# A change to a kernel

A Trainium2 kernel in raw Bass. Each change is traced through the code before it is run; then its result is given, and at the end why.

## The inputs

From the reference program:

~~~python
kernel_name = 'mk_prb_d1_jaxref_r8_e23d6b'
~~~

The reference program's inputs, by name, type and shape:

~~~text
L0_attn_x: float32 [16, 256, 128]
L0_attn_w_q: float32 [128, 128]
L0_attn_s_q: float32 []
L0_attn_b_q: float32 [128]
L0_attn_w_k: float32 [128, 128]
L0_attn_s_k: float32 []
L0_attn_b_k: float32 [128]
L0_attn_w_v: float32 [128, 128]
L0_attn_s_v: float32 []
L0_attn_b_v: float32 [128]
L0_attn_w_o: float32 [128, 128]
L0_attn_s_o: float32 []
L0_attn_b_o: float32 [128]
L0_ffn_k0: bool [256, 512]
L0_ffn_k1: bool [512, 512]
L0_ffn_k2: bool [512, 128]
L0_ffn_s0: float32 []
L0_ffn_s1: float32 []
L0_ffn_s2: float32 []
~~~

## The kernel

This version passes the check below. Parts that the changes do not touch are left out, as marked.

~~~python
import itertools
from contextlib import ExitStack
import concourse.bass as bass
from concourse import mybir
BATCH, SEQ, HID = 16, 256, 128
HEADS, DH = 16, 8
HALF = HEADS // 2
FEAT = 512
P = 128
TT = SEQ // P
FB = FEAT // P
PARTS = 2
ROWS = DH * PARTS * PARTS
MROWS = ROWS + PARTS
TILE = P // 2
COLS = HALF * SEQ
QUARTER = HALF // 2
HROWS = PARTS * QUARTER * TT
GROUP = 4
GROUPS = HEADS // GROUP
VC = 32
# ... lines 22 to 28 left out
K_UP = 2.0 ** 14
SCORE_UP = 2.0 ** 28
# ... lines 31 to 36 stand in the diff
        "l0b": 1, "qk": 1, "l1b": 1,
        "max1": 2, "l2": 2, "v": 2, "xT": 2, "l1a": 2}
class Step:
    def __init__(self, first):
        self.first = first
    def has(self, lag):
        return 0 <= self.first - lag < BATCH
    def batch(self, lag):
        return self.first - lag
    def par(self, lag):
        return self.batch(lag) % 2
    def third(self, lag):
        return self.batch(lag) % 3
    def wait(self, eng, sem, per_batch, lag, k):
        v = per_batch * self.batch(lag) + k
        if v > 0:
            eng.wait_ge(sem, v)
    def wait_dma(self, eng, sems, lag, later=1):
# ... lines 55 to 62 stand in the diff
    ALU, ACT, AX = mybir.AluOpType, mybir.ActivationFunctionType, mybir.AxisListType
    q_scratch = nc.dram_tensor("q_scratch", (2 * DH, PARTS, HALF, SEQ), f16, kind="Internal").ap()
    k_scratch = nc.dram_tensor("k_scratch", (2 * DH, PARTS, HALF, SEQ), f16, kind="Internal").ap()
    with ExitStack() as ctx:
        def sb(name, shape, dt):
            return ctx.enter_context(nc.sbuf_tensor(name, shape, dt))
        def sem(name):
            return ctx.enter_context(nc.semaphore(name))
        w_sb = sb("w_sb", [P, 4, HID], f32)
        bqkv_sb = sb("bqkv_sb", [P, 3], f32)
        bo_sb = sb("bo_sb", [P, 1, HID], f32)
        sc_sb = sb("sc_sb", [P, 7], f32)
# ... lines 75 to 81 left out
        sc_down = sb("sc_down", [P, 3], f32)
        sgn = sb("sgn", [P, 8], f32)
        ffn_scale = sb("ffn_scale", [P, 1], f32)
        ident = sb("ident", [P, P], f32)
# ... lines 86 to 95 left out
        exp_scale = sb("exp_scale", [P, 1], f32)
# ... lines 97 to 105 left out
        xres = [sb(f"xres{n}", [P, TT, HID], f32) for n in range(2)]
        xT = [sb(f"xT{n}", [P, SEQ], f32) for n in range(2)]
# ... lines 108 to 113 left out
        neg_max = sb("neg_max", [P, 2, 2, QUARTER, TT], f32)
# ... lines 115 to 117 left out
        v_ext = [sb(f"v_ext{n}", [P, TT, HEADS, VC], f32) for n in range(2)]
        r0_hi = sb("r0_hi", [P, FB, SEQ], f16)
        r0_lo = sb("r0_lo", [P, FB, SEQ], f16)
        r1_hi = sb("r1_hi", [P, FB, SEQ], f16)
        r1_lo = sb("r1_lo", [P, FB, SEQ], f16)
        ffn = [sb(f"ffn{n}", [P, TT, HID], f32) for n in range(2)]
# ... lines 124 to 126 left out
        probs = [sb(f"probs{n}", [P, GROUP, TT, SEQ], f32) for n in range(GROUPS)]
        turned = sb("turned", [P, GROUPS, SEQ // TURN, VC], f32)
        rden = sb("rden", [P, GROUPS, SEQ // TURN], f32)
        ctxn = sb("ctxn", [P, SEQ // TURN, GROUPS, DH], f32)
        ctx_back = sb("ctx_back", [P, SEQ], f32)
        ctxT = sb("ctxT", [P, SEQ], f32)
        outs = [sb(f"outs{n}", [P, TT, HID], f32) for n in range(2)]
        def bank(name, count=1):
            return ctx.enter_context(nc.psum_tensor(name, [P, count * 2 * SEQ], f32))
# ... lines 136 to 146 stand in the diff
        bo_loaded = sem("bo_loaded")
        ffn_weights_loaded = sem("ffn_weights_loaded")
        x_loaded = [sem(f"x_loaded{n}") for n in range(2)]
        hi_stored = sem("hi_stored")
        lo_stored = sem("lo_stored")
        rows_loaded = sem("rows_loaded")
        max_rows_loaded = [sem(f"max_rows_loaded{n}") for n in range(2)]
        out_stored = [sem(f"out_stored{n}") for n in range(2)]
# ... lines 155 to 179 left out
        xres_ready = sem("xres_ready")
# ... lines 181 to 187 left out
        s_psum = sem("s_psum")
        max_ready = sem("max_ready")
        max_hi_ready = sem("max_hi_ready")
        max_parts_ready = sem("max_parts_ready")
        max_part_zeroed = sem("max_part_zeroed")
        maxT_psum = sem("maxT_psum")
        max_rows_ready = sem("max_rows_ready")
        v_psum = sem("v_psum")
        v_ready = sem("v_ready")
# ... lines 197 to 199 left out
        l1_psum = sem("l1_psum")
        r1_hi_ready = sem("r1_hi_ready")
        r1_ready = sem("r1_ready")
        l2_psum = sem("l2_psum")
        ffn_ready = sem("ffn_ready")
        y_ready = sem("y_ready")
# ... lines 206 to 213 stand in the diff
        o_psum = sem("o_psum")
        out_ready = sem("out_ready")
        N_ATTN_DMAS = 3
        N_FFN_DMAS = 3
# ... lines 218 to 223 stand in the diff
            engine.tensor_tensor(xT_lo[s.par(lag)][:, :], xT[s.par(lag)][:, :], xT_hi[s.par(lag)][:, :],
                                 ALU.subtract).then_inc(xT_split, 1)
        def split_qk(s, engine, eng, lag):
            s.wait(eng, hi_ready, 1, lag, 1)
            s.wait(eng, lo_stored, 16 * 2, lag + 1, 16 * 2)
            engine.tensor_tensor(qk_part[:, 1, :, :], qk[:, :, :], qk_part[:, 0, :, :], ALU.subtract
                                 ).then_inc(lo_ready, 1)
        def store_q(s, eng, part, ready, stored):
            s.wait(eng, ready, 1, -1, 1)
            eng.dma_start(q_scratch[:, part], qk_part[:, part, 0, :]).then_inc(stored, 16)
        def load_q_rows(s, eng, lag):
            s.wait(eng, hi_stored, 32, lag, 32)
            s.wait(eng, lo_stored, 32, lag, 32)
            for par in range(2):
                q_src = q_scratch[par * DH:(par + 1) * DH].rearrange("d (a x) e t -> (d a) x (e t)", x=1)
                eng.dma_start(q_rows[s.third(lag)][par * TILE:par * TILE + ROWS, :],
                              q_src.to_broadcast([DH * PARTS, PARTS, COLS])).then_inc(rows_loaded, 16)
        @block.sync
        def _(sp):
# ... lines 243 to 294 left out
            def load_k_rows(s, b, stored):
                s.wait(sp, stored, 32, -1, 32)
                for par in range(2):
                    first = par * TILE + b
                    k_src = k_scratch[par * DH:(par + 1) * DH, b:b + 1].rearrange("d x e t -> d x (e t)")
                    sp.dma_start(k_rows[s.third(-1)][first:first + ROWS - b:PARTS, :],
                                 k_src.to_broadcast([DH, PARTS, COLS])).then_inc(rows_loaded, 16)
            def store_max(s, lag, half):
                for par in range(2):
                    sp.dma_start(q_rows[s.third(lag)][par * TILE + ROWS:par * TILE + MROWS,
                                                    half * COLS // 2:(half + 1) * COLS // 2],
                                 max_rows[half][par * HROWS:(par + 1) * HROWS, :]).then_inc(max_rows_loaded[half], 16)
            def load_weights():
                u32 = mybir.dt.uint32
                for dst, src, loaded in (
                        (w_sb[:, :, :], w4, attn_weights_loaded),
                        (sc_sb[:, :], sc7.to_broadcast([P, 7]), attn_weights_loaded),
                        (bqkv_sb[:, :], bqkv, attn_weights_loaded),
                        (k0_sb[:, :, :].bitcast(u32), k0.rearrange("(a p) f -> p a f", p=P), ffn_weights_loaded),
                        (k1_sb[:, :, :].bitcast(u32), k1.rearrange("(a p) f -> p a f", p=P), ffn_weights_loaded),
# ... lines 315 to 321 stand in the diff
        def _(pool):
            def step(s):
                if s.has(0) and s.first != 0:
# ... lines 325 to 347 left out
                if s.first == -1:
                    for n in range(2):
                        nc.gpsimd.memset(max_part[n][:, :], 0.0).then_inc(max_part_zeroed, 1)
                    for n in range(2):
                        nc.gpsimd.memset(v_ext[n][:, :, :, :], 0.0).then_inc(v_zeroed, 1)
                    pool.wait_ge(v_zeroed, 2)
                    pool.wait_ge(max_part_zeroed, 2)
# ... lines 355 to 377 stand in the diff
                s.wait(pool, max_ready, HALF, lag, QUARTER * (half + 1))
                s.wait(pool, maxT_psum, 2, lag + 1, half + 1)
                nc.gpsimd.tensor_scalar(max_down[:, :, :], full.rearrange("p x h t -> p x (h t)"), 1.0 / MAX_UP, None,
                                        ALU.mult).then_inc(max_hi_ready, 1)
                nc.gpsimd.tensor_scalar(part[:, :, 0].rearrange("p x h t -> p x (h t)"),
                                        full.rearrange("p x h t -> p x (h t)"), 1.0 / MAX_UP, None, ALU.mult
                                        ).then_inc(max_hi_ready, 1)
                s.wait(pool, max_hi_ready, 4, lag, 2 * half + 2)
                nc.gpsimd.tensor_tensor(part[:, :, 1].rearrange("p x h t -> p x (h t)"), max_down[:, :, :],
                                        part[:, :, 0].rearrange("p x h t -> p x (h t)"), ALU.subtract
                                        ).then_inc(max_parts_ready, 1)
            def residual(s):
# ... lines 390 to 392 left out
                s.wait(pool, y_ready, 1, 2, 1)
                nc.gpsimd.tensor_tensor(xres[s.par(0)][:, :, :], xin[s.par(0)][:, :, :],
                                        bo_sb[:, :, :].to_broadcast([P, TT, HID]), ALU.add
                                        ).then_inc(xres_ready, 1)
# ... lines 397 to 399 left out
            nc.gpsimd.memset(ident[:, :], 0.0).then_inc(ident_zeroed, 1)
            nc.gpsimd.memset(ident16[:, :], 0.0).then_inc(ident_zeroed, 1)
            pool.wait_ge(ident_zeroed, 2)
            for m in (ident, ident16):
                nc.gpsimd.affine_select(out=m[:, :], in_=m[:, :], compare_op=ALU.not_equal, fill=1.0, base=0,
                                        pattern=[[-1, P]], channel_multiplier=1).then_inc(ident_ready, 1)
# ... lines 406 to 412 stand in the diff
                nc.scalar.activation(dst[:, 2 * k:2 * k + 2, :].rearrange("p m t -> p (m t)"), b[:, :],
                                     ACT.Relu).then_inc(ready, 1)
            def step(s):
                for j in range(HALF):
                    if s.has(2):
# ... lines 418 to 433 stand in the diff
                        relu_hi(0, psum("l0a"), r0_hi, r0_hi_ready)
# ... lines 435 to 445 stand in the diff
                    if j == 4 and s.has(-1):
                        s.wait(act, xT_psum, 1, -1, 1)
                        s.wait(act, v_psum, 1, 1, 1)
                        s.wait(act, l0_psum, 2, 1, 2)
                        for dst in (xT, xT_hi):
                            nc.scalar.activation(dst[s.par(-1)][:, :], psum("xT")[:, TT * HID:], ACT.Copy, scale=X_UP
                                                 ).then_inc(xT_copied, 1)
# ... lines 453 to 473 stand in the diff
                        s.wait(act, qk_psum, 1, -1, 1)
                        s.wait(act, lo_ready, 1, 0, 1)
                        for n in range(2):
                            nc.scalar.activation(qk[:, n, :], psum("qk")[:, n * SEQ:(n + 1) * SEQ], ACT.Identity,
                                                 scale=rows_scale[:, n:n + 1], bias=rows_bias[:, n:n + 1]
# ... lines 479 to 484 left out
                    if j == 7 and s.has(0):
                        s.wait(act, l1_psum, 2, 0, 1)
                        s.wait(act, l2_psum, 1, 1, 1)
                        relu_hi(0, psum("l1a"), r1_hi, r1_hi_ready)
            def second_layer_weights(half):
                act.wait_ge(signs_ready, 1)
                act.wait_ge(ffn_weights_loaded, 16 * N_FFN_DMAS)
                blocks = slice(half * FB // 2, (half + 1) * FB // 2)
# ... lines 493 to 509 stand in the diff
                s.wait_dma(dve, x_loaded, -1)
                for t in range(TT):
                    nc.vector.bn_stats(stats[:, t, :], xin[s.par(-1)][:, t, :]).then_inc(ln_step, 1)
            def relu_lo(k, b, hi, lo, ready):
                nc.vector.scalar_tensor_tensor(
                    out=lo[:, 2 * k:2 * k + 2, :].rearrange("p m t -> p (m t)"), in0=b[:, :], scalar=0.0,
                    in1=hi[:, 2 * k:2 * k + 2, :].rearrange("p m t -> p (m t)"),
                    op0=ALU.max, op1=ALU.subtract).then_inc(ready, 1)
            def step(s):
                if s.first == -1:
# ... lines 520 to 523 left out
                    for tt in range(TT):
                        last = nc.vector.tensor_scalar(xn[:, tt, :], xin[0][:, tt, :], meanvar[:, tt, 0:1],
                                                       rstd[:, tt:tt + 1], ALU.subtract, ALU.mult)
                    last.then_inc(xn_ready, 1)
# ... lines 528 to 531 left out
                for j in range(HALF):
                    if s.has(1):
# ... lines 534 to 542 stand in the diff
                        s.wait(dve, r1_hi_ready, 2, 1, 2)
                        s.wait(dve, l2_psum, 1, 2, 1)
                        relu_lo(1, psum("l1b"), r1_hi, r1_lo, r1_ready)
                    if j == 1 and s.has(-1) and s.first != -1:
                        moments(s)
# ... lines 548 to 565 stand in the diff
                    if j == 4 and s.first == 0:
                        third_layer_weights()
# ... lines 568 to 580 stand in the diff
                        s.wait(dve, lo_ready, 1, 0, 1)
                        nc.vector.tensor_copy(qk_part[:, 0, :, :], qk[:, :, :]).then_inc(hi_ready, 1)
                    if j == 7 and s.first == -1:
                        split_qk(s, nc.vector, dve, -1)
                    if j == 7 and s.has(0):
                        s.wait(dve, r1_hi_ready, 2, 0, 1)
                        s.wait(dve, l2_psum, 1, 1, 1)
                        relu_lo(0, psum("l1a"), r1_hi, r1_lo, r1_ready)
            def moments(s):
                s.wait(dve, xn_ready, 1, 0, 1)
                s.wait(dve, ln_step, TT, -1, TT)
                for tt in range(TT):
# ... lines 593 to 601 stand in the diff
                nc.vector.tensor_scalar(sc_down[:, :], sc_sb[:, 0:3], 1.0 / X_UP, None, ALU.mult
# ... lines 603 to 610 left out
                nc.vector.tensor_scalar(sgn[:, 6:7], sgn[:, 1:2], -W1_DOWN, None, ALU.mult).then_inc(signs_ready, 1)
                nc.vector.tensor_tensor(sgn[:, 2:4], sgn[:, 0:2], s01, ALU.mult).then_inc(setup_step, 1)
            def first_layer_weights():
# ... lines 614 to 617 left out
                nc.vector.tensor_scalar(w0[:, :], w0d[:, :], sgn[:, 4:5], None, ALU.mult).then_inc(w0_ready, 1)
            def row_scales():
# ... lines 620 to 652 left out
                nc.vector.reciprocal(most_qk[:, :], score_up[:, :]).then_inc(bound_step, 1)
                dve.wait_ge(bound_step, 11)
                nc.vector.tensor_tensor(up[:, 0:1], up[:, 0:1], most_qk[:, :], ALU.mult).then_inc(bound_step, 1)
# ... lines 656 to 660 left out
            def third_layer_weights():
                nc.vector.scalar_tensor_tensor(out=ffn_scale[:, :], in0=sgn[:, 2:3], scalar=FFN_SCALE,
                                               in1=sgn[:, 3:4], op0=ALU.mult, op1=ALU.mult).then_inc(setup_step, 1)
                nc.vector.tensor_scalar(w2[:, :, :], k2_sb[:, :, :], 2.0, -1.0, ALU.mult, ALU.add)
# ... lines 665 to 671 stand in the diff
            USERS = [("max1", 2, max_rows_ready, 2, 2), ("l0a", 0, r0_ready, 2, 1), ("l2", 1, ffn_ready, 1, 1),
                     ("l0b", 0, r0_ready, 2, 2), ("v", 1, v_ready, 1, 1), ("xT", -1, xT_copied, 2, 2),
                     ("max0", 1, max_rows_ready, 2, 1), ("qk", -1, qk_scaled, 2, 2), ("o", 3, out_ready, 1, 1),
                     ("l1a", 0, r1_ready, 2, 1), ("l1b", 0, r1_ready, 2, 2)]
            def take_bank(s, name):
                users = [u for u in USERS if WORK[u[0]] == WORK[name]]
                at = [u[0] for u in users].index(name)
                for back in range(1, len(users) + 1):
                    _, lag, done, per_batch, k = users[(at - back) % len(users)]
                    lag += 1 if back > at else 0
                    if s.has(lag):
                        s.wait(pe, done, per_batch, lag, k)
                        break
                return psum(name)
            def rows_of(rows, n, head, lines):
# ... lines 687 to 702 stand in the diff
                        c = (TT * par + kt) * SEQ
                        last = mm(dst[:, c:c + SEQ], k[:, kt * P:(kt + 1) * P], q, start=True, stop=True)
                last.then_inc(st_psum, 1)
            def scores_for_max(s, j):
                if j == 0:
# ... lines 708 to 714 stand in the diff
                        c = (TT * par + qt) * SEQ
                        last = mm(dst[:, c:c + SEQ], q[:, qt * P:(qt + 1) * P], k, start=True, stop=True)
                last.then_inc(s_psum, 1)
            def context(s, lag, half):
                s.wait(pe, probs_ready, HALF, lag, QUARTER * (half + 1))
# ... lines 720 to 735 stand in the diff
                    c = (2 * k + m) * P
                    for n, part in enumerate((xT_hi, xT_lo)):
                        last = mm(b[:, m * SEQ:(m + 1) * SEQ], w0[:, c:c + P], part[s.par(0)][:, :],
                                  start=n == 0, stop=n == 1)
                last.then_inc(l0_psum, 1)
            def layer1_block(b, m):
                for kk in range(FB):
                    for n, part in enumerate((r0_hi, r0_lo)):
                        last = mm(b[:, (m % 2) * SEQ:(m % 2 + 1) * SEQ], w1[:, kk, m * P:(m + 1) * P],
                                  part[:, kk, :], start=kk == n == 0, stop=kk == FB - 1 and n == 1)
                return last
            def layer2_tile(b, t):
                for kk in range(FB):
                    for n, part in enumerate((r1_hi, r1_lo)):
# ... lines 750 to 758 stand in the diff
                        pe.wait_ge(ones_loaded, 96)
                    if s.has(1):
                        scores_for_max(s, j)
# ... lines 762 to 768 stand in the diff
                        if s.first == 0:
                            pe.wait_ge(w0_ready, 1)
                        s.wait(pe, xT_split, 1, 0, 1)
                        layer0(s, 0, take_bank(s, "l0a"))
# ... lines 773 to 790 stand in the diff
                        for tt in range(TT):
                            c = (TT + tt) * P
                            last = nc.tensor.transpose(b[:, c:c + P], xn[:, tt, :], ident[:, :])
                        last.then_inc(xT_psum, 1)
                    if j == 3 and s.first == -1:
                        pe.wait_ge(most_ready, 1)
                        mm(work[0][:, 2:3], ones_f32[:, :], most_qk[:, :], start=True, stop=True
                           ).then_inc(most_psum, 1)
                        keep_warm(WARM_QK)
# ... lines 800 to 806 stand in the diff
                        for n in range(2):
                            last = mm(b[:, n * SEQ:(n + 1) * SEQ], w_sb[:, n, :], xT[s.par(-1)][:, :],
# ... lines 809 to 820 stand in the diff
                        s.wait(pe, r0_ready, 2, 0, 2)
                        if s.has(1):
                            s.wait(pe, v_ready, 1, 1, 1)
                        layer1_block(take_bank(s, "l1a"), 0)
                    if j == 7 and s.has(0):
                        layer1_block(psum("l1a"), 1).then_inc(l1_psum, 1)
# ... lines 827 to 837 left out
            pe.wait_ge(ones_ready, 3)
# ... lines 839 to 845 stand in the diff
    import numpy as np
# ... lines 847 to 856 left out
    arrays = {
        "x": np.asarray(L0_attn_x),
        "w4": w4,
        "bqkv": np.stack([by_parity_dim_head(L0_attn_b_q), by_parity_dim_head(L0_attn_b_k), by_tile_group(L0_attn_b_v)],
                         axis=1),
# ... lines 862 to 876 left out
~~~

## The check

Each version is built for the chip and then run in the instruction-level simulator with its race detector on. The run must end, and the outputs must be finite and agree with the reference within bounds. A version can fail by a data race, a semaphore race, a deadlock, NaN or inf, wrong values, a read of memory that it has not written, or a refusal by the build. The simulator fills memory that was never written with NaN and refuses most reads of bytes that still belong to an earlier tile.

## Change 1, to the kernel above

~~~diff
--- before.py
+++ after.py
@@ -31,6 +31,7 @@
 MAX_UP = 2.0 ** 14
 FFN_SCALE = 2.0 * 2.0 * 2.0 / (X_UP * W0_DOWN * W1_DOWN)
 FIRST_STEP, LAST_STEP = -2, BATCH + 3
+LAST_STEADY = BATCH - 1
 WARM_START, WARM_QK, WARM_ROWS = 16, 6, 4
 TURN = 32
 WORK = {"l0a": 0, "max0": 0, "o": 0,
@@ -55,8 +56,8 @@
         v = 16 * (self.batch(lag) // 2 + later)
         if v > 0:
             eng.wait_ge(sems[self.par(lag)], v)
-def run_steps(eng, step):
-    for i in range(FIRST_STEP, LAST_STEP + 1):
+def run_steps(step, last):
+    for i in range(FIRST_STEP, last + 1):
         step(Step(i))
 def build(nc, x, w4, bqkv, bo, sc7, k0, k1, k2, out):
     f32, bf16, f16, u8 = mybir.dt.float32, mybir.dt.bfloat16, mybir.dt.float16, mybir.dt.uint8
@@ -136,11 +137,14 @@
         s_pair = bank("s_pair", 2)
         st_pair = bank("st_pair", 2)
         ctx_bank = bank("ctx_bank")
-        work = [bank(f"work{n}") for n in range(3)]
+        work_pair = bank("work_pair", 2)
+        work = [work_pair[:, 0:2 * SEQ], work_pair[:, 2 * SEQ:], bank("work2")]
         def max_pairs(b):
             return [st_pair, s_pair] if b == 0 else [s_pair]
-        def exp_pairs(b):
-            return [st_pair, s_pair] if b == BATCH - 1 else [st_pair]
+        def last_max_pair(j):
+            return [s_pair, st_pair, s_pair, st_pair, work_pair, s_pair, st_pair, work_pair][j]
+        def last_exp_pair(n):
+            return st_pair if n == 0 else [s_pair, st_pair, work_pair][(n - 1) % 3]
         def psum(name):
             return work[WORK[name]]
         attn_weights_loaded = sem("attn_weights_loaded")
@@ -206,8 +210,11 @@
         st_psum = sem("st_psum")
         probs_ready = sem("probs_ready")
         ctx_psum = sem("ctx_psum")
+        last_ctx_psum = sem("last_ctx_psum")
         ctx_turned = sem("ctx_turned")
         rden_ready = sem("rden_ready")
+        last_rden_ready = sem("last_rden_ready")
+        last_ctxn_ready = sem("last_ctxn_ready")
         ctxn_ready = sem("ctxn_ready")
         ctx_back_ready = sem("ctx_back_ready")
         ctxT_ready = sem("ctxT_ready")
@@ -218,6 +225,8 @@
         LOADS = 16 * 8
         MAX_LOADS = 16 * 2
         block = ctx.enter_context(nc.Block())
+        def wait_group(s, eng, lag, g):
+            eng.wait_ge(last_ctx_psum, (3 - lag) * GROUPS + g - 1)
         def split_xT(s, engine, eng, lag):
             s.wait(eng, xT_copied, 2, lag, 2)
             s.wait(eng, l0_psum, 2, lag + 2, 2)
@@ -315,7 +324,7 @@
                         (k2_sb[:, :, :].bitcast(u32), k2.rearrange("(a p) f -> p a f", p=P), ffn_weights_loaded),
                         (bo_sb[:, 0, :], bo.to_broadcast([P, HID]), bo_loaded)):
                     sp.dma_start(dst, src).then_inc(loaded, 16)
-            run_steps(sp, step)
+            run_steps(step, LAST_STEP)
             for n in range(2):
                 sp.wait_ge(out_stored[n], 16 * BATCH // 2)
         @block.gpsimd
@@ -355,23 +364,39 @@
                     for n in range(2):
                         nc.gpsimd.memset(v_ext[n][:, :, :, DH:DH + 1], 1.0).then_inc(v_ones_ready, 1)
                 if s.has(2):
-                    s.wait(pool, ffn_ready, 1, 2, 1)
-                    s.wait(pool, xres_ready, 1, 2, 1)
-                    s.wait(pool, out_ready, 1, 4, 1)
-                    nc.gpsimd.tensor_tensor(y[s.par(2)][:, :, :], ffn[s.par(2)][:, :, :], xres[s.par(2)][:, :, :],
-                                            ALU.add).then_inc(y_ready, 1)
+                    add_ffn(s, 2)
                 if s.has(0):
                     residual(s)
                 if s.has(3):
-                    s.wait(pool, rden_ready, 1, 3, 1)
                     s.wait(pool, ctx_turned, 2, 3, 2)
-                    s.wait(pool, ctx_back_ready, 1, 4, 1)
-                    nc.gpsimd.tensor_tensor(
-                        ctxn[:, :, :, :].rearrange("p b g d -> p g b d"), turned[:, :, :, 0:DH],
-                        rden[:, :, :].unsqueeze(3).to_broadcast([P, GROUPS, SEQ // TURN, DH]), ALU.mult
-                        ).then_inc(ctxn_ready, 1)
+                    normalise(s, 3, GROUPS)
                 if s.has(1):
                     split_max(s, 1, 0)
+            def drain(s):
+                add_ffn(s, 2)
+                split_max(s, 2, 1)
+                split_max(s, 1, 0)
+                split_max(s, 1, 1)
+                s.wait(pool, ctx_turned, 2, 3, 2)
+                normalise(s, 3, GROUPS)
+                s.wait(pool, ctx_turned, 2, 2, 2)
+                normalise(s, 2, GROUPS)
+                add_ffn(s, 1)
+                s.wait(pool, ctx_turned, 2, 1, 2)
+                normalise(s, 1, GROUPS - 1)
+            def add_ffn(s, lag):
+                s.wait(pool, ffn_ready, 1, lag, 1)
+                s.wait(pool, xres_ready, 1, lag, 1)
+                s.wait(pool, out_ready, 1, lag + 2, 1)
+                nc.gpsimd.tensor_tensor(y[s.par(lag)][:, :, :], ffn[s.par(lag)][:, :, :], xres[s.par(lag)][:, :, :],
+                                        ALU.add).then_inc(y_ready, 1)
+            def normalise(s, lag, groups):
+                s.wait(pool, rden_ready, 1, lag, 1)
+                s.wait(pool, ctx_back_ready, 1, lag + 1, 1)
+                nc.gpsimd.tensor_tensor(
+                    ctxn[:, :, 0:groups, :].rearrange("p b g d -> p g b d"), turned[:, 0:groups, :, 0:DH],
+                    rden[:, 0:groups, :].unsqueeze(3).to_broadcast([P, groups, SEQ // TURN, DH]), ALU.mult
+                    ).then_inc(ctxn_ready, 1)
             def split_max(s, lag, half):
                 full = neg_max[:, half]
                 part = max_part[half][:, 0:2 * HROWS].rearrange("p (x r h t) -> p x r h t", x=2, r=PARTS, h=QUARTER)
@@ -406,7 +431,8 @@
             nc.gpsimd.memset(ones[:, :], MAX_UP).then_inc(ones_ready, 1)
             nc.gpsimd.memset(zeros[:, :], 0.0).then_inc(ones_ready, 1)
             nc.gpsimd.memset(ones_f32[:, :], 1.0).then_inc(ones_ready, 1)
-            run_steps(pool, step)
+            run_steps(step, LAST_STEADY)
+            drain(Step(BATCH))
         @block.scalar
         def _(act):
             def relu_hi(k, b, dst, ready):
@@ -418,16 +444,13 @@
                         s.wait(act, st_psum, HALF, 2, j + 1)
                         if j % QUARTER == 0:
                             s.wait(act, ctx_psum, 2, 3, j // QUARTER + 1)
-                        pairs = exp_pairs(s.batch(2))
-                        nc.scalar.activation(
-                            probs[j // 2][:, j % 2 * 2:j % 2 * 2 + 2, :, :].rearrange("p h k q -> p (h k q)"),
-                            pairs[j % len(pairs)][:, :], ACT.Exp, scale=exp_scale[:, :]).then_inc(probs_ready, 1)
+                        exps(j, st_pair)
                     if j == 0 and s.has(1):
                         s.wait(act, l1_psum, 2, 1, 2)
                         s.wait(act, l2_psum, 1, 2, 1)
                         relu_hi(1, psum("l1b"), r1_hi, r1_hi_ready)
                     if j == 0 and s.has(2):
-                        copy_max(s, 2, 1)
+                        copy_max(s, 2, 1, psum("max1"))
                     if j == 2 and s.has(0):
                         s.wait(act, l1_psum, 2, 1, 2)
                         s.wait(act, l0_psum, 2, 0, 1)
@@ -435,11 +458,7 @@
                     if j == 2 and s.has(1):
                         if s.first == 1:
                             act.wait_ge(w2_ready, 1)
-                        s.wait(act, l2_psum, 1, 1, 1)
-                        s.wait(act, y_ready, 1, 3, 1)
-                        nc.scalar.activation(ffn[s.par(1)][:, :, :].rearrange("p t c -> p (t c)"),
-                                             psum("l2")[:, 0:TT * HID], ACT.Copy, scale=ffn_scale[:, :]
-                                             ).then_inc(ffn_ready, 1)
+                        ffn_out(s)
                     if j == 3 and s.has(0):
                         s.wait(act, l0_psum, 2, 0, 2)
                         relu_hi(1, psum("l0b"), r0_hi, r0_hi_ready)
@@ -453,21 +472,14 @@
                     if j == 4 and s.first == 0:
                         load_q_rows(s, act, 0)
                     if j == 4 and s.has(1):
-                        s.wait(act, v_psum, 1, 1, 1)
                         s.wait(act, ctx_psum, 2, 3, 2)
                         if s.first == 1:
                             act.wait_ge(v_ones_ready, 2)
-                        nc.scalar.activation(
-                            v_ext[s.par(1)][:, :, :, 0:DH],
-                            psum("v")[:, 0:TT * HID].rearrange("p (t h d) -> p t h d", t=TT, d=DH), ACT.Copy
-                        ).then_inc(v_ready, 1)
+                        values(s)
                     if j == 4 and s.has(3):
-                        s.wait(act, ctx_back_ready, 1, 3, 1)
-                        s.wait(act, o_psum, 1, 4, 1)
-                        nc.scalar.activation(ctxT[:, :], ctx_back[:, :], ACT.Identity, scale=sc_down[:, 2:3],
-                                             bias=bqkv_sb[:, 2:3]).then_inc(ctxT_ready, 1)
+                        scale_context(s, 3)
                     if j == 5 and s.has(1):
-                        copy_max(s, 1, 0)
+                        copy_max(s, 1, 0, psum("max0"))
                     if j == 6 and s.has(-1):
                         if s.first == -1:
                             act.wait_ge(rows_scale_ready, 3)
@@ -493,17 +505,67 @@
                 nc.scalar.activation(w1[:, blocks, :].rearrange("p a f -> p (a f)"),
                                      k1_sb[:, blocks, :].rearrange("p a f -> p (a f)"), ACT.Identity,
                                      scale=sgn[:, 5:6], bias=sgn[:, 6:7]).then_inc(w1_ready, 1)
-            def copy_max(s, lag, half):
+            def exps(j, pair):
+                nc.scalar.activation(
+                    probs[j // 2][:, j % 2 * 2:j % 2 * 2 + 2, :, :].rearrange("p h k q -> p (h k q)"),
+                    pair[:, :], ACT.Exp, scale=exp_scale[:, :]).then_inc(probs_ready, 1)
+            def ffn_out(s):
+                s.wait(act, l2_psum, 1, 1, 1)
+                s.wait(act, y_ready, 1, 3, 1)
+                nc.scalar.activation(ffn[s.par(1)][:, :, :].rearrange("p t c -> p (t c)"),
+                                     psum("l2")[:, 0:TT * HID], ACT.Copy, scale=ffn_scale[:, :]
+                                     ).then_inc(ffn_ready, 1)
+            def values(s):
+                s.wait(act, v_psum, 1, 1, 1)
+                nc.scalar.activation(
+                    v_ext[s.par(1)][:, :, :, 0:DH],
+                    psum("v")[:, 0:TT * HID].rearrange("p (t h d) -> p t h d", t=TT, d=DH), ACT.Copy
+                ).then_inc(v_ready, 1)
+            def scale_context(s, lag):
+                s.wait(act, ctx_back_ready, 1, lag, 1)
+                s.wait(act, o_psum, 1, lag + 1, 1)
+                nc.scalar.activation(ctxT[:, :], ctx_back[:, :], ACT.Identity, scale=sc_down[:, 2:3],
+                                     bias=bqkv_sb[:, 2:3]).then_inc(ctxT_ready, 1)
+            def drain(s):
+                def last_exps(lag, j):
+                    s.wait(act, st_psum, HALF, lag, j + 1)
+                    if lag == 1 or j >= QUARTER:
+                        if j % 2 == 0:
+                            wait_group(s, act, lag + 1, j // 2)
+                    elif j == 0:
+                        s.wait(act, ctx_psum, 2, 3, 1)
+                    exps(j, last_exp_pair((2 - lag) * HALF + j))
+                last_exps(2, 0)
+                s.wait(act, l1_psum, 2, 1, 2)
+                s.wait(act, l2_psum, 1, 2, 1)
+                relu_hi(1, psum("l1b"), r1_hi, r1_hi_ready)
+                copy_max(s, 2, 1, work[2])
+                ffn_out(s)
+                copy_max(s, 1, 0, work[2])
+                wait_group(s, act, 3, 3)
+                values(s)
+                for j in range(1, 5):
+                    last_exps(2, j)
+                copy_max(s, 1, 1, work[2])
+                scale_context(s, 3)
+                for j in range(5, HALF):
+                    last_exps(2, j)
+                for j in range(HALF):
+                    last_exps(1, j)
+                scale_context(s, 2)
+                scale_context(s, 1)
+            def copy_max(s, lag, half, b):
                 s.wait(act, maxT_psum, 2, lag, half + 1)
                 s.wait(act, max_rows_loaded[half], MAX_LOADS, lag + 1, MAX_LOADS)
-                src = psum(f"max{half}")[:, :].bitcast(f16)
+                src = b[:, :].bitcast(f16)
                 nc.scalar.activation(max_rows[half][:, :], src[0:2 * HROWS, 0:P], ACT.Copy
                                      ).then_inc(max_rows_ready, 1)
             act.wait_ge(half_ready, 2)
             nc.scalar.activation(table_load[:, :], eps[:, :], ACT.Exp)
             act.wait_ge(attn_weights_loaded, 16 * N_ATTN_DMAS)
             nc.scalar.activation(w_abs[:, :, :], w_sb[:, 0:2, :], ACT.Abs).then_inc(w_abs_ready, 1)
-            run_steps(act, step)
+            run_steps(step, LAST_STEADY)
+            drain(Step(BATCH))
         @block.vector
         def _(dve):
             def token_stats(s):
@@ -534,9 +596,7 @@
                         s.wait(dve, s_psum, HALF, 1, j + 1)
                         s.wait(dve, max_parts_ready, 2, 2, j // QUARTER + 1)
                         pairs = max_pairs(s.batch(1))
-                        nc.vector.tensor_reduce(out=neg_max[:, j // QUARTER, :, j % QUARTER, :],
-                                                in_=pairs[j % len(pairs)][:, :].rearrange("p (x q k) -> p x q k", x=2, q=TT),
-                                                op=ALU.max, axis=AX.X, negate=True).then_inc(max_ready, 1)
+                        maxima(j, pairs[j % len(pairs)])
                     if j == 0 and s.has(-1) and s.first != -1:
                         token_stats(s)
                     if j == 1 and s.has(1):
@@ -548,18 +608,13 @@
                     if j == 1 and s.has(3):
                         turn_context(s, 3, 1)
                     if j == 2 and s.has(3):
-                        s.wait(dve, ctx_turned, 2, 3, 2)
-                        s.wait(dve, ctxn_ready, 1, 4, 1)
-                        nc.vector.reciprocal(rden[:, :, :], turned[:, :, :, DH]).then_inc(rden_ready, 1)
+                        denominators(s, 3, GROUPS)
                     if j == 3 and s.has(0):
                         s.wait(dve, l1_psum, 2, 1, 2)
                         s.wait(dve, r0_hi_ready, 2, 0, 1)
                         relu_lo(0, psum("l0a"), r0_hi, r0_lo, r0_ready)
                     if j == 4 and s.has(3):
-                        s.wait(dve, ctxn_ready, 1, 3, 1)
-                        s.wait(dve, ctxT_ready, 1, 4, 1)
-                        nc.vector.transpose(ctx_back[:, :], ctxn[:, :, :, :].rearrange("p b g d -> p (b g d)")
-                                            ).then_inc(ctx_back_ready, 1)
+                        turn_back(s, 3)
                     if j == 4 and s.has(0):
                         s.wait(dve, r0_hi_ready, 2, 0, 2)
                         relu_lo(1, psum("l0b"), r0_hi, r0_lo, r0_ready)
@@ -568,13 +623,7 @@
                     if j == 5 and s.has(2):
                         turn_context(s, 2, 0)
                     if j == 6 and s.has(3):
-                        s.wait(dve, o_psum, 1, 3, 1)
-                        s.wait(dve, y_ready, 1, 3, 1)
-                        s.wait_dma(dve, out_stored, 3, later=0)
-                        nc.vector.scalar_tensor_tensor(
-                            out=outs[s.par(3)][:, :, :].rearrange("p t c -> p (t c)"), in0=psum("o")[:, 0:TT * HID],
-                            scalar=sc_sb[:, 3:4], in1=y[s.par(3)][:, :, :].rearrange("p t c -> p (t c)"),
-                            op0=ALU.mult, op1=ALU.add).then_inc(out_ready, 1)
+                        finish(s, 3, psum("o"))
                     if j == 7 and s.has(-1):
                         s.wait(dve, qk_scaled, 2, -1, 2)
                         s.wait(dve, hi_stored, 32, 0, 32)
@@ -593,9 +642,71 @@
                     nc.vector.bn_aggr(meanvar[:, tt, :], stats[:, tt, :]).then_inc(meanvar_ready, 1)
             def turn_context(s, lag, half):
                 s.wait(dve, ctx_psum, 2, lag, half + 1)
+                turn_groups(s, lag, 2 * half, 2)
+            def turn_groups(s, lag, first, count):
                 s.wait(dve, ctxn_ready, 1, lag + 1, 1)
-                nc.vector.transpose(turned[:, 2 * half:2 * half + 2, :, :].rearrange("p g b c -> p (g b c)"),
-                                    ctx_bank[:, :]).then_inc(ctx_turned, 1)
+                c = first % 2 * SEQ
+                nc.vector.transpose(turned[:, first:first + count, :, :].rearrange("p g b c -> p (g b c)"),
+                                    ctx_bank[:, c:c + count * SEQ]).then_inc(ctx_turned, 1)
+            def maxima(j, pair):
+                nc.vector.tensor_reduce(out=neg_max[:, j // QUARTER, :, j % QUARTER, :],
+                                        in_=pair[:, :].rearrange("p (x q k) -> p x q k", x=2, q=TT),
+                                        op=ALU.max, axis=AX.X, negate=True).then_inc(max_ready, 1)
+            def denominators(s, lag, groups):
+                s.wait(dve, ctx_turned, 2, lag, 2)
+                s.wait(dve, ctxn_ready, 1, lag + 1, 1)
+                nc.vector.reciprocal(rden[:, 0:groups, :], turned[:, 0:groups, :, DH]).then_inc(rden_ready, 1)
+            def turn_back(s, lag):
+                s.wait(dve, ctxn_ready, 1, lag, 1)
+                s.wait(dve, ctxT_ready, 1, lag + 1, 1)
+                nc.vector.transpose(ctx_back[:, :], ctxn[:, :, :, :].rearrange("p b g d -> p (b g d)")
+                                    ).then_inc(ctx_back_ready, 1)
+            def finish(s, lag, b):
+                s.wait(dve, o_psum, 1, lag, 1)
+                s.wait(dve, y_ready, 1, lag, 1)
+                s.wait_dma(dve, out_stored, lag, later=0)
+                nc.vector.scalar_tensor_tensor(
+                    out=outs[s.par(lag)][:, :, :].rearrange("p t c -> p (t c)"), in0=b[:, 0:TT * HID],
+                    scalar=sc_sb[:, 3:4], in1=y[s.par(lag)][:, :, :].rearrange("p t c -> p (t c)"),
+                    op0=ALU.mult, op1=ALU.add).then_inc(out_ready, 1)
+            def drain(s):
+                for j in range(HALF):
+                    s.wait(dve, s_psum, HALF, 1, j + 1)
+                    s.wait(dve, max_parts_ready, 2, 2, j // QUARTER + 1)
+                    maxima(j, last_max_pair(j))
+                    if j == 1:
+                        s.wait(dve, r1_hi_ready, 2, 1, 2)
+                        s.wait(dve, l2_psum, 1, 2, 1)
+                        relu_lo(1, psum("l1b"), r1_hi, r1_lo, r1_ready)
+                wait_group(s, dve, 3, 3)
+                turn_groups(s, 3, 2, 2)
+                denominators(s, 3, GROUPS)
+                turn_back(s, 3)
+                wait_group(s, dve, 2, 1)
+                turn_groups(s, 2, 0, 2)
+                finish(s, 3, work[2])
+                wait_group(s, dve, 2, 3)
+                turn_groups(s, 2, 2, 2)
+                denominators(s, 2, GROUPS)
+                turn_back(s, 2)
+                wait_group(s, dve, 1, 1)
+                turn_groups(s, 1, 0, 2)
+                wait_group(s, dve, 1, 2)
+                turn_groups(s, 1, 2, 1)
+                denominators(s, 1, GROUPS - 1)
+                wait_group(s, dve, 1, 3)
+                turn_groups(s, 1, 3, 1)
+                dve.wait_ge(ctx_turned, 2 * BATCH + 1)
+                nc.vector.reciprocal(rden[:, GROUPS - 1, :], turned[:, GROUPS - 1, :, DH]).then_inc(last_rden_ready, 1)
+                dve.wait_ge(last_rden_ready, 1)
+                s.wait(dve, ctx_back_ready, 1, 2, 1)
+                nc.vector.tensor_tensor(ctxn[:, :, GROUPS - 1, :], turned[:, GROUPS - 1, :, 0:DH],
+                                        rden[:, GROUPS - 1, :].unsqueeze(2).to_broadcast([P, SEQ // TURN, DH]),
+                                        ALU.mult).then_inc(last_ctxn_ready, 1)
+                dve.wait_ge(last_ctxn_ready, 1)
+                turn_back(s, 1)
+                finish(s, 2, work[2])
+                finish(s, 1, work[2])
             def scale_signs():
                 s01 = sc_sb[:, 4:6]
                 dve.wait_ge(attn_weights_loaded, 16 * N_ATTN_DMAS)
@@ -665,7 +776,8 @@
                 dve.wait_ge(setup_step, 5)
                 nc.vector.tensor_tensor(ffn_scale[:, :], ffn_scale[:, :], sc_sb[:, 6:7], ALU.mult
                                         ).then_inc(w2_ready, 1)
-            run_steps(dve, step)
+            run_steps(step, LAST_STEADY)
+            drain(Step(BATCH))
         @block.tensor
         def _(pe):
             mm = nc.tensor.matmul
@@ -687,16 +799,13 @@
                 base, c = head % 2 * TILE, head // 2 * SEQ
                 return rows[n][base:base + lines, c:c + SEQ]
             def scores_for_exp(s, lag, j):
-                b = s.batch(lag)
-                pairs = exp_pairs(b)
+                s.wait(pe, probs_ready, HALF, lag, j)
+                if s.batch(lag) == 0 and j == 0:
+                    s.wait(pe, max_ready, HALF, lag, HALF - 1)
+                exp_scores(s, lag, j, st_pair)
+            def exp_scores(s, lag, j, dst):
                 if j % QUARTER == 0:
                     s.wait(pe, max_rows_loaded[j // QUARTER], MAX_LOADS, lag, MAX_LOADS)
-                s.wait(pe, probs_ready, HALF, lag, j if j == 0 else j + 1 - len(pairs))
-                if b == 0 and j == 0:
-                    s.wait(pe, max_ready, HALF, lag, HALF - 1)
-                if b == BATCH - 1 and j == 1:
-                    s.wait(pe, max_ready, HALF, lag, HALF)
-                dst = pairs[j % len(pairs)]
                 for kt in range(TT):
                     for par in range(2):
                         q, k = (rows_of(rows, s.third(lag), 2 * j + par, MROWS) for rows in (q_rows, k_rows))
@@ -708,7 +817,8 @@
                     s.wait(pe, rows_loaded, LOADS, 1, LOADS)
                 pairs = max_pairs(s.batch(1))
                 s.wait(pe, max_ready, HALF, 1, j + 1 - len(pairs))
-                dst = pairs[j % len(pairs)]
+                max_scores(s, j, pairs[j % len(pairs)])
+            def max_scores(s, j, dst):
                 for qt in range(TT):
                     for par in range(2):
                         q, k = (rows_of(rows, s.third(1), 2 * j + par, MROWS) for rows in (q_rows, k_rows))
@@ -720,16 +830,18 @@
                 s.wait(pe, ctx_turned, 2, lag, half)
                 if half == 0:
                     s.wait(pe, v_ready, 1, lag, 1)
-                for g in range(2 * half, 2 * half + 2):
-                    for kt in range(TT):
-                        for j in range(GROUP):
-                            last = mm(ctx_bank[VC * j:VC * (j + 1), g % 2 * SEQ:(g % 2 + 1) * SEQ],
-                                      v_ext[s.par(lag)][:, kt, GROUP * g + j, :],
-                                      probs[g][:, j, kt, :], start=kt == 0, stop=kt == TT - 1)
-                last.then_inc(ctx_psum, 1)
-            def max_to_rows(s, lag, half):
+                context_group(s, lag, 2 * half)
+                context_group(s, lag, 2 * half + 1).then_inc(ctx_psum, 1)
+            def context_group(s, lag, g):
+                for kt in range(TT):
+                    for j in range(GROUP):
+                        last = mm(ctx_bank[VC * j:VC * (j + 1), g % 2 * SEQ:(g % 2 + 1) * SEQ],
+                                  v_ext[s.par(lag)][:, kt, GROUP * g + j, :],
+                                  probs[g][:, j, kt, :], start=kt == 0, stop=kt == TT - 1)
+                return last
+            def max_to_rows(s, lag, half, b):
                 s.wait(pe, max_parts_ready, 2, lag, half + 1)
-                b = take_bank(s, f"max{half}")[:, :].bitcast(f16)
+                b = b[:, :].bitcast(f16)
                 nc.tensor.transpose(b[:, 0:P], max_part[half][:, :], ident16[:, :]).then_inc(maxT_psum, 1)
             def layer0(s, k, b):
                 for m in range(2):
@@ -750,9 +862,105 @@
                         last = mm(b[:, t * HID:(t + 1) * HID], part[:, kk, t * P:(t + 1) * P], w2[:, kk, :],
                                   start=kk == n == 0, stop=kk == FB - 1 and n == 1)
                 return last
-            def keep_warm(n, b=None):
+            def layer2(s, b):
+                s.wait(pe, r1_ready, 2, 1, 2)
+                layer2_tile(b, 0)
+                layer2_tile(b, 1).then_inc(l2_psum, 1)
+            def values(s, b):
+                for kt in range(TT):
+                    last = mm(b[:, kt * HID:(kt + 1) * HID], xT[s.par(1)][:, kt * P:(kt + 1) * P],
+                              w_sb[:, 2, :], start=True, stop=True)
+                last.then_inc(v_psum, 1)
+            def output(s, lag, b):
+                s.wait(pe, ctxT_ready, 1, lag, 1)
+                for q in range(TT):
+                    last = mm(b[:, q * HID:(q + 1) * HID], ctxT[:, q * P:(q + 1) * P], w_sb[:, 3, :],
+                              start=True, stop=True)
+                last.then_inc(o_psum, 1)
+            def drain(s):
+                b = work[2]
+                def maxima(j):
+                    if j == 0:
+                        s.wait(pe, rows_loaded, LOADS, 1, LOADS)
+                    if j == 1:
+                        s.wait(pe, probs_ready, HALF, 2, 1)
+                    elif j == 4:
+                        s.wait(pe, r1_ready, 2, 1, 2)
+                        s.wait(pe, out_ready, 1, 4, 1)
+                        s.wait(pe, max_rows_ready, 2, 2, 1)
+                    else:
+                        s.wait(pe, max_ready, HALF, 1, {0: 0, 2: 1, 3: 2}.get(j, j - 2))
+                    max_scores(s, j, last_max_pair(j))
+                def exps(lag, j):
+                    n = (2 - lag) * HALF + j
+                    if n <= 3:
+                        s.wait(pe, max_ready, HALF, 1, n + 5)
+                    else:
+                        s.wait(pe, probs_ready, HALF, 2, n - 2)
+                    exp_scores(s, lag, j, last_exp_pair(n))
+                def group(lag, g):
+                    if lag < 3:
+                        s.wait(pe, probs_ready, HALF, lag, 2 * g + 2)
+                    if lag == 1:
+                        s.wait(pe, v_ready, 1, 1, 1)
+                    if g % 2 == 0:
+                        s.wait(pe, ctx_turned, 2, lag, g // 2)
+                    if lag == 1 and g == 3:
+                        s.wait(pe, ctx_turned, 2, lag, 2)
+                    context_group(s, lag, g).then_inc(last_ctx_psum, 1)
+                maxima(0)
+                layer1_block(psum("l1b"), 3).then_inc(l1_psum, 1)
+                maxima(1)
+                maxima(2)
+                group(3, 2)
+                s.wait(pe, r1_ready, 2, 1, 1)
+                max_to_rows(s, 2, 1, b)
+                maxima(3)
+                maxima(4)
+                group(3, 3)
+                s.wait(pe, max_rows_ready, 2, 2, 2)
+                layer2(s, b)
+                maxima(5)
+                maxima(6)
+                s.wait(pe, ffn_ready, 1, 1, 1)
+                max_to_rows(s, 1, 0, b)
+                maxima(7)
+                s.wait(pe, max_rows_ready, 2, 1, 1)
+                values(s, b)
+                exps(2, 1)
+                exps(2, 2)
+                exps(2, 3)
+                exps(2, 4)
+                group(2, 0)
+                exps(2, 5)
+                s.wait(pe, v_ready, 1, 1, 1)
+                max_to_rows(s, 1, 1, b)
+                exps(2, 6)
+                group(2, 1)
+                exps(2, 7)
+                exps(1, 0)
+                s.wait(pe, max_rows_ready, 2, 1, 2)
+                output(s, 3, b)
+                exps(1, 1)
+                group(2, 2)
+                exps(1, 2)
+                group(2, 3)
+                exps(1, 3)
+                exps(1, 4)
+                group(1, 0)
+                exps(1, 5)
+                group(1, 1)
+                exps(1, 6)
+                exps(1, 7)
+                group(1, 2)
+                s.wait(pe, out_ready, 1, 3, 1)
+                output(s, 2, b)
+                group(1, 3)
+                s.wait(pe, out_ready, 1, 2, 1)
+                output(s, 1, b)
+            def keep_warm(n):
                 for _ in range(n):
-                    nc.tensor.transpose((st_pair if b is None else b)[:, 0:P], ident[:, :], ident[:, :])
+                    nc.tensor.transpose(st_pair[:, 0:P], ident[:, :], ident[:, :])
             def step(s):
                 for j in range(HALF):
                     if s.first == 1 and j == 0:
@@ -762,7 +970,7 @@
                     if j == 0 and s.has(1):
                         layer1_block(psum("l1b"), 3).then_inc(l1_psum, 1)
                     if j == 0 and s.has(2):
-                        max_to_rows(s, 2, 1)
+                        max_to_rows(s, 2, 1, take_bank(s, "max1"))
                     if j == 1 and s.has(3):
                         context(s, 3, 1)
                     if j == 2 and s.has(0):
@@ -773,18 +981,11 @@
                     if j == 2 and s.has(1):
                         if s.first == 1:
                             pe.wait_ge(w2_ready, 1)
-                        s.wait(pe, r1_ready, 2, 1, 2)
-                        b = take_bank(s, "l2")
-                        layer2_tile(b, 0)
-                        layer2_tile(b, 1).then_inc(l2_psum, 1)
+                        layer2(s, take_bank(s, "l2"))
                     if j == 3 and s.has(0):
                         layer0(s, 1, take_bank(s, "l0b"))
                     if j == 3 and s.has(1):
-                        b = take_bank(s, "v")
-                        for kt in range(TT):
-                            last = mm(b[:, kt * HID:(kt + 1) * HID], xT[s.par(1)][:, kt * P:(kt + 1) * P],
-                                      w_sb[:, 2, :], start=True, stop=True)
-                        last.then_inc(v_psum, 1)
+                        values(s, take_bank(s, "v"))
                     if j == 3 and s.has(-1):
                         b = psum("xT") if s.has(1) else take_bank(s, "xT")
                         s.wait(pe, xn_ready, 1, -1, 1)
@@ -800,7 +1001,7 @@
                     if j == 4 and s.has(2):
                         context(s, 2, 0)
                     if j == 5 and s.has(1):
-                        max_to_rows(s, 1, 0)
+                        max_to_rows(s, 1, 0, take_bank(s, "max0"))
                     if j == 5 and s.has(-1):
                         b = take_bank(s, "qk")
                         s.wait(pe, xT_copied, 2, -1, 2)
@@ -809,12 +1010,7 @@
                                       start=True, stop=True)
                         last.then_inc(qk_psum, 1)
                     if j == 6 and s.has(3):
-                        b = take_bank(s, "o")
-                        s.wait(pe, ctxT_ready, 1, 3, 1)
-                        for q in range(TT):
-                            last = mm(b[:, q * HID:(q + 1) * HID], ctxT[:, q * P:(q + 1) * P], w_sb[:, 3, :],
-                                      start=True, stop=True)
-                        last.then_inc(o_psum, 1)
+                        output(s, 3, take_bank(s, "o"))
                     if j == 6 and s.has(0):
                         if s.first == 0:
                             pe.wait_ge(w1_ready, 2)
@@ -839,7 +1035,8 @@
             for n in range(2):
                 last = mm(work[0][:, n:n + 1], w_abs[:, n, :], ones_f32[:, 0:1], start=True, stop=True)
             last.then_inc(w_sum_psum, 1)
-            run_steps(pe, step)
+            run_steps(step, LAST_STEADY)
+            drain(Step(BATCH))
 def kernel(L0_attn_x, L0_attn_w_q, L0_attn_s_q, L0_attn_b_q, L0_attn_w_k, L0_attn_s_k, L0_attn_b_k,
            L0_attn_w_v, L0_attn_s_v, L0_attn_b_v, L0_attn_w_o, L0_attn_s_o, L0_attn_b_o,
            L0_ffn_k0, L0_ffn_k1, L0_ffn_k2, L0_ffn_s0, L0_ffn_s1, L0_ffn_s2):
~~~

### Trace

**Step 1. Hunks, in order.**
- `LAST_STEADY = 15`; `run_steps(step, last)`. Sync keeps `LAST_STEP` (19).
- PSUM: `work_pair` (2 banks) replaces two work banks; `work[0]`, `work[1]` become slices; new `last_max_pair`, `last_exp_pair`.
- New semaphores `last_ctx_psum`, `last_rden_ready`, `last_ctxn_ready`; new `wait_group`.
- Pool: `add_ffn`, `normalise(groups)`, `drain`.
- ACT: `exps`, `ffn_out`, `values`, `scale_context`, `copy_max(..., b)`, `drain`.
- DVE: `maxima`, `turn_groups`, `denominators`, `turn_back`, `finish`, `drain`.
- PE: `exp_scores`, `max_scores`, `context_group`, `layer2`, `values`, `output`, `drain`; `keep_warm` loses `b`.

**Step 2. Space and operands.** PSUM holds 2+2+1+2+1 = 8 banks of 512 fp32, exactly the 8 that exist. Each `mm` writes 256 columns at most, and `work_pair` columns 0:512 and 512:1024 fall on bank edges. `last_exp_pair` and `last_max_pair` return tensors indexed `[:, :]`; the slices in `work` accept the same indexing. Pool touches no PSUM in `drain`.

**Step 3. Where the steady part stops.** `Step(16)` has lag 1 = batch 15, 2 = 14, 3 = 13. After step 15, `context(s, 2, 0)` has done half 0 of batch 13, so `ctx_psum` = 27, and DVE's `turn_context(s, 2, 0)` leaves `ctx_turned` = 27. The call that issues exp scores is not printed. The old wait `b == 0 and j == 0: max_ready ... HALF - 1` fits j=0 being issued one step early, which matches `drain` starting at `exps(2, 1)`.

**Step 4. Max scores: is each pair free?** `max_ready` base is 120.
- j=0, s_pair: waits 120.
- j=1, st_pair: `probs_ready` 113, the exp of (14,0).
- j=2, s_pair: 121. j=3, st_pair: 122.
- j=4, work_pair: `r1_ready` 32 (l1b; `relu_lo` itself waits on ACT's `r1_hi_ready`), `out_ready` 13 (o, batch 12), `max_rows_ready` 29 (max0, batch 14). Both banks are covered.
- j=5, s_pair: 123, after j=2. j=6, st_pair: 124, after j=3. j=7, work_pair: 125, after j=4.

Every reuse has its reader counted.

**Step 5. Exp scores.** n=1 takes s_pair after 126 (max 5), n=2 st_pair after 127 (max 6), n=3 work_pair after 128 (max 7). For n≥4, `probs_ready` 112+n-2 means exp n-3 has finished, and n-3 is the former user in the cycle of three. ACT reads `last_exp_pair((2 - lag) * HALF + j)`, the same index. At n=15 the wait is 125: exp n=12 done.

**Step 6. Context groups.** Increment order is (3,2),(3,3),(2,0)…(2,3),(1,0)…(1,3), values 1 to 10. `wait_group` gives (3,2)→1, (3,3)→2, (2,0)→3, (2,3)→6, (1,1)→8, (1,2)→9, (1,3)→10. Does lag 3 lack a probs wait? `maxima(1)` already waited 113, above batch 13's 112. Does lag 2 lack `v_ready` 15? ACT copied batch 14's values in step 15, before the exp counted by 113; a PE wait on 113 precedes. `values` on ACT overwrites `v_ext[1]` only after group (3,3).

`ctx_turned` runs 28, 29, 30, 31, 32, 33. PE waits 27 for (3,2), 28 for (2,0), 29 for (2,2), 30 for (1,0), 31 for (1,2), 32 for (1,3). The last is needed, since DVE reads group 2 from the same bank alone; it is there. `start` of a second group clears has_written bits only after the first group's matmuls ended, because `context_group` runs both `kt` values before returning.

**Step 7. Probs overwritten?** Batch 14: j=0 waits `ctx_psum` 27, covering probs 0 and 1; j=4 and j=6 wait groups (3,2), (3,3). Batch 15: each even j waits (2, j//2). Closed.

**Step 8. work[2] in sequence.** l1a read (`r1_ready` 31) → max1 of 14 → `max_rows_ready` 30 → l2 → `ffn_ready` 16 → max0 of 15 → 31 → v → `v_ready` 16 → max1 of 15 → 32 → o of 13 → `out_ready` 14 → o of 14 → 15 → o of 15. ACT and DVE read `work[2]` in each case.

**Step 9. Last normalisation.** Pool writes `ctxn` groups 0:3 while DVE may write group 3. Per block of 32 elements these are elements 0..23 and 24..31, disjoint. Both wait `ctx_back_ready` 15. `turn_back(s, 1)` waits `ctxn_ready` 16 and DVE waited `last_ctxn_ready`. `rden[:, 3]` is rewritten after `ctxn_ready` 15, so Pool's batch 14 read is over. The last reciprocal waits 33, and the multiply waits `last_rden_ready`: these same-engine reads after writes have semaphores, one of the cures that the Trainium skill names in its VectorE DRAIN warning. Shapes are all [128, 8, 8].

**Step 10. max_down on Pool.** `split_max(2,1)` is followed directly by `split_max(1,0)`, which overwrites `max_down`. This is a write after a read by the same elementwise engine on the same partitions. It is ordered by a chain: `split_max(1,0)` waits `max_ready` 124, which DVE raises after waiting `s_psum` 124, and PE issues those scores after `max_to_rows(2,1)` has waited `max_parts_ready` 30, the increment of the instruction that read `max_down`. The overwrite of `max_part[0]` waits `maxT_psum` 29, `max_part[1]` waits 30.

**Step 11. Deadlock walk.**
- PE `maxima(4)` needs DVE `relu_lo`, which needs ACT `relu_hi`, after `l1_psum` 32 issued following `maxima(0)`. ACT's first exp has its scores already.
- PE's `max_to_rows(1,0)` needs Pool's split at `max_ready` 124, met by DVE j=0..3; DVE j=4 needs `max_parts_ready` 30, from `split_max(2,1)`.
- ACT blocks in `copy_max(1,1)` until PE passes `exps(2,5)` (115), already met by exp 2.
- PE `exps(1,0)` needs 118, ACT's exp 5, after `scale_context(3)`: DVE `turn_back(3)`, Pool `normalise(3)`, after `split_max(1,1)` at 128. All precede.
- `group(1,0)` needs `ctx_turned` 30, after `finish(3)`: PE `output(3)` is earlier.
- `output(2)` needs `scale_context(2)`, after ACT exp 15, whose scores are issued earlier.
- DVE `finish(2)` follows group (1,3), which PE issues after `output(2)`; `output(1)` then waits 15. No cycle.

**Step 12. Sync.** Its step body is not printed. `exps(1,0)` needs batch 15's half 0 stored before batch 13's output; the old program also produced max0 (j=5) before o (j=6), so a natural order fits. Half 1 of batch 15 is needed at `exps(1,4)`, after `output(3)`. Load counts: ACT's `copy_max` waits 480 before each new store, and PE's waits on 480 come before the stores raising it to 512.

**Step 13. Tails.** `y`: `add_ffn(1)` waits `out_ready` 14, after `finish(3)` read y[1]. `finish` store waits: 16·7 = 112 for batches 14 and 15, correct. All of `out_ready` reaches 16, which sync's end needs.

**Step 14. Weighing.** No fault is found in printed lines. The riskiest new access is the max-score write into `work_pair` at j=4, closed by the three waits `r1_ready`, `out_ready`, `max_rows_ready`. Residual doubt lies in the hidden sync order and the interleaved `ctxn` writes. The forecast is a pass.

Verdict before the run: it passes the check (chance of passing: 86 in 100).

### Result

The version passed the check.

## Why change 1 passed

A near version failed with a data race:

~~~text
RaceCondition: Single-core race (core 0)
READ(k_rows0) without proper synchronization with prior op WRITE(k_rows0) that updates rows_loaded to 2032, but this READ only waited on rows_loaded >= 1920. The prior op is SDMA packets on HWDGE queue of SP (qSPDynamicHW) engines 0,1,2,3,4,5,6,7 (#282 on engine 0).
Prior Instruction I-555 :  SP DMACopy wait:S[lo_stored]>=512 out=[dt.float16@k_rows0_set+2048:[[4096, 16], [1, 1], [1, 2048]]] in=[dt.float16@k_scratch_set+2048:[[4096, 8], [0, 2], [1, 2048]]] queue=qSPDynamicHW mode=Copy oob_is_err=True cce_op=AluOpType.bypass single_packet=False ant_dge_precooked=False  update:S[rows_loaded]+=16
[cut]
~~~

From that version to this one:

~~~diff
--- before.py
+++ after.py
@@ -881,4 +881,6 @@
                 b = work[2]
                 def maxima(j):
+                    if j == 0:
+                        s.wait(pe, rows_loaded, LOADS, 1, LOADS)
                     if j == 1:
                         s.wait(pe, probs_ready, HALF, 2, 1)
~~~

The easiest place to break the hand-written drain is its first read of batch 15's rows. `drain` no longer goes through `scores_for_max`, so the wait there must be restated. In `Step(16)`, lag 1 is batch 15. `s.wait(pe, rows_loaded, LOADS, 1, LOADS)` under `if j == 0:` waits for 128·15 + 128 = 2048, all eight loads of that batch. Batch 15 uses slot 15 % 3 = 0, which is `k_rows0`.

The near version lacks those two lines. Its PE had waited only for 1920 = 128·15, the target for batch 14. The message names the SP load that raises `rows_loaded` to 2032, the seventh of batch 15's eight, with `lo_stored` at 512 = 32·16. The message does not name the reading instruction; likely it is a matmul of `maxima(0)`. In that version `max_ready` 120 says that batch 14's maxima are done and does not order the load that the message names.

The deciding rule is the message's: a read needs proper synchronization with the prior DMA that writes its bytes, here PE's wait for `rows_loaded` 2048. The Trainium skill's DMA page agrees that data has landed only at the full count. One wait serves every later max and exp score of batch 15, since PE executes it first.

On a chip. No chip run of this version is shown, and a pass in the simulator leaves that open.

The trace in hindsight. The forecast was right, but the trace never tested the line that decides the near version. Step 4 gave j=0 only as "waits 120" and omitted the 2048 wait on `rows_loaded`; its count of `max_ready` is right, but it tests PSUM reuse, not row arrival. Step 12 is false in "ACT's `copy_max` waits 480 before each new store": `copy_max(s, 2, 1, work[2])` waits 32·13 + 32 = 448, and only the two batch 15 calls wait 480. The other counts hold on recount. Step 12 rested on the left-out sync body, and step 3 inferred the unprinted call of the exp scores. The pass settles both doubts for the simulator, as well as the interleaved `ctxn` writes of step 9.

To carry over. When a steady loop's tail is rewritten by hand and bypasses a helper, list every wait in that helper, DMA arrival waits included, and confirm that before the access it guards the tail restates each with its batch's full count, replaces it to suit the new buffers, or already has a wait that implies it.
